# Layer-1 norm factors: folds 1 and 2 of the Newton iteration moved from GpSimd to the Vector engine, with the first chunk's late steps rescheduled

A Trainium2 kernel in raw Bass, reviewed for correctness before it was run.

## The reference

~~~python
import numpy as np
import jax
import jax.numpy as jnp
def _softmax(x, axis=-1):
    return jax.nn.softmax(x, axis=axis)
def _gelu(x):
    return jax.nn.gelu(x, approximate=True)
def _silu(x):
    return jax.nn.silu(x)
def _sigmoid(x):
    return jax.nn.sigmoid(x)
def _layernorm(x, axis=-1, eps=1e-05):
    m = jnp.mean(x, axis=axis, keepdims=True)
    v = jnp.var(x, axis=axis, keepdims=True)
    return (x - m) / jnp.sqrt(v + eps)
def _scatter_add(tgt, idx, src, axis=0):
    return tgt.at[idx].add(src)
def _segment_sum(src, seg, n):
    return jax.ops.segment_sum(src, seg, n)
kernel_name = 'mk_adj_preln_d2_adj_r2_9b021c'
def setup_inputs(seed: int=0):
    np.random.seed(seed)
    _w = jnp.asarray
    def _rec_inputs():
        import jax
        import jax.numpy as jnp
        _gk = jax.random.key(seed)
        x = -0.0005207 + 1.001 * jax.random.normal(jax.random.fold_in(_gk, 1), (8192, 128), jnp.float32)
        _a = jax.random.bernoulli(jax.random.fold_in(_gk, 2), 0.00195312, (8192, 8192))
        _a = jnp.logical_or(_a, jnp.swapaxes(_a, -1, -2))
        _a = jnp.logical_or(_a, jnp.eye(8192, dtype=bool))
        adj = _a.astype(jnp.int32)
        return (x, adj)
    x, adj = _rec_inputs()
    def _L0_gnn_setup():
        import jax, jax.numpy as jnp
        import numpy as np
        N = 4096
        F_IN = 128
        F_OUT = 128
        ALPHA = 0.2
        NEG_BIG = -9000000000000000.0
        key = jax.random.key(seed)
        k1, k2, k3, k4 = jax.random.split(key, 4)
        h = jax.random.normal(k1, (N, F_IN), dtype=jnp.float32)
        adj = jax.random.randint(k2, (N, N), 0, 2, dtype=jnp.int32)
        W = jax.random.normal(k3, (F_IN, F_OUT), dtype=jnp.float32) * (1.414 / np.sqrt(F_IN))
        a = jax.random.normal(k4, (2 * F_OUT, 1), dtype=jnp.float32) * (1.414 / np.sqrt(2 * F_OUT))
        return {'h': h, 'adj': adj, 'W': W, 'a': a}
    _L0_gnn_all = _L0_gnn_setup()
    _L0_gnn_in = {k: v for k, v in _L0_gnn_all.items() if k in ('W', 'a')}
    del _L0_gnn_all
    def _L1_gnn_setup():
        import jax, jax.numpy as jnp
        import numpy as np
        N, D, H = (4096, 128, 128)
        KEEP_RATIO = 0.5
        TEMP = 1.0
        COS_EPS = 0.0001
        NEG = -9000000000000000.0
        def _cos_normalize(x):
            n = jnp.linalg.norm(x, axis=-1, keepdims=True)
            return x / jnp.maximum(n, COS_EPS)
        key = jax.random.key(seed)
        k1, k2, k3, k4 = jax.random.split(key, 4)
        features = jax.random.normal(k1, (N, D), dtype=jnp.float32)
        adj = jax.random.randint(k2, (N, N), 0, 2, dtype=jnp.int32)
        Wq = jax.random.normal(k3, (H, D), dtype=jnp.float32) * 0.001
        Wk = jax.random.normal(k4, (H, D), dtype=jnp.float32) * 0.001
        return {'features': features, 'adj': adj, 'Wq': Wq, 'Wk': Wk}
    _L1_gnn_all = _L1_gnn_setup()
    _L1_gnn_in = {k: v for k, v in _L1_gnn_all.items() if k in ('Wq', 'Wk')}
    del _L1_gnn_all
    return {'x': x, 'adj': adj, 'L0_gnn_W': _L0_gnn_in['W'], 'L0_gnn_a': _L0_gnn_in['a'], 'L1_gnn_Wq': _L1_gnn_in['Wq'], 'L1_gnn_Wk': _L1_gnn_in['Wk']}
def reference(x, adj, L0_gnn_W, L0_gnn_a, L1_gnn_Wq, L1_gnn_Wk):
    import jax
    import jax.numpy as jnp
    def _L0_gnn_ref(h, adj, W, a):
        import jax, jax.numpy as jnp
        import numpy as np
        N = 4096
        F_IN = 128
        F_OUT = 128
        ALPHA = 0.2
        NEG_BIG = -9000000000000000.0
        wh = h @ W
        wh1 = wh @ a[:F_OUT, :]
        wh2 = wh @ a[F_OUT:, :]
        e = wh1 + wh2.T
        e = jnp.where(e > 0, e, ALPHA * e)
        e = jnp.where(adj > 0, e, NEG_BIG)
        attention = jax.nn.softmax(e, axis=-1)
        h_prime = attention @ wh
        return jax.nn.elu(h_prime)
    def _L1_gnn_ref(features, adj, Wq, Wk):
        import jax, jax.numpy as jnp
        import numpy as np
        N, D, H = (4096, 128, 128)
        KEEP_RATIO = 0.5
        TEMP = 1.0
        COS_EPS = 0.0001
        NEG = -9000000000000000.0
        def _cos_normalize(x):
            n = jnp.linalg.norm(x, axis=-1, keepdims=True)
            return x / jnp.maximum(n, COS_EPS)
        Qn = _cos_normalize(features @ Wq.T)
        Kn = _cos_normalize(features @ Wk.T)
        raw_att = Kn @ Qn.T
        att = jnp.where(adj > 0, raw_att, NEG) * TEMP
        att = jax.nn.softmax(att, axis=1)
        prop_fea = att @ features
        adj_mask = (jnp.sum(adj, axis=1) > 0).astype(features.dtype)[:, None]
        prop_fea = adj_mask * prop_fea + (1.0 - adj_mask) * features
        return (1.0 - KEEP_RATIO) * prop_fea + KEEP_RATIO * features
    h = jnp.maximum(_layernorm(x, axis=-1), 0.0)
    x = x + _L0_gnn_ref(h, adj, L0_gnn_W, L0_gnn_a)
    h = jnp.maximum(_layernorm(x, axis=-1), 0.0)
    x = x + _L1_gnn_ref(h, adj, L1_gnn_Wq, L1_gnn_Wk)
    return x
_drawn_inputs = setup_inputs
def setup_inputs(seed=0):
    import zlib
    import numpy as np
    out = dict(_drawn_inputs(seed))
    spreads = {}
    factors = {}
    for name, (base, spread) in spreads.items():
        noise = np.random.default_rng([zlib.crc32(name.encode()), seed]).standard_normal(out[name].shape)
        drawn = base * np.exp(spread * noise) if base else spread * noise
        out[name] = jnp.asarray(drawn.astype(out[name].dtype))
    for name, factor in factors.items():
        out[name] = (out[name] * factor).astype(out[name].dtype)
    return out
~~~

## The kernel before

This version passed the check below.

Parts that the change does not touch are left out, as marked.

~~~python
import numpy as np
import concourse.bass as bass
from concourse import mybir
from contextlib import ExitStack
F32, F16, I32 = mybir.dt.float32, mybir.dt.float16, mybir.dt.int32
ALU = mybir.AluOpType
ACT = mybir.ActivationFunctionType
AX = mybir.AxisListType
N, D, P = 8192, 128, 128
T = N // P
IW = 512
NI = N // IW
NJ = T // 2
STEP = 2048
RING = 4
RING0 = 8
LAG = 3
C0 = 1024
NC0 = N // C0
IT0 = C0 // P
U0 = T // (STEP // C0)
G0 = U0 // RING0
IT1 = IW // P
G1 = T // (STEP // IW) // RING
LINE = 8
HALF = D + LINE
VW = D + 2
UW = 2 * D + 2
US = HALF + D
UH = LINE - 2
TG = T // 4
X_GROUPS = (0, 2, 4, 8, 12, TG)
LEAD = 7
ZD = 2
EPS = 1e-5
ALPHA = 0.2
LIFT = 10.0
LIFT_V = 4.0
BELOW = 1.0 - 2.0 ** -11
EMPTY = 2.0 ** -110
COS_EPS = 1e-4
ZT = 4
ZR = 4
TINY = 1e-30
LIFT_H = 64.0
W_TOP = 4096.0
EARLY = 5
LATE = 12
FOLDS = (0, 16, 48, T)
ROOT_STEPS = 15
ROOT_GUESS = 0x5F3759DF
LN = ("diff", "total", "m2", "dsq", "between", "var", "rstd", "nbias")
EPI0 = ("den", "neg", "elu", "x1", "stats") + LN + ("hi", "lo")
EPI1 = ("some", "max", "recip", "scale", "keep", "kept", "lows", "y")
def graph_layers(nc, x, adj, w, wt, a, wqk, wkq, out):
    ctx = ExitStack()
    with ctx:
        def sb(name, shape, dt=F32):
            return ctx.enter_context(nc.sbuf_tensor(name, shape, dt))
        def sem(name):
            return ctx.enter_context(nc.semaphore(name))
        a_rows = nc.dram_tensor("a_rows", [T, P], F32, kind="Internal").ap()
        x1_dram = nc.dram_tensor("x1_dram", [P, N], F32, kind="Internal").ap()
        k_rows = nc.dram_tensor("k_rows", [T, P], F32, kind="Internal").ap()
# ... lines 65 to 128 left out
        bank = ctx.enter_context(nc.psum_tensor("bank", [P, 8, 512], F32))
# ... lines 130 to 174 left out
        s_wtop = sem("weight_tops_ready")
        s_wk = sem("weight_split_step")
        s_nh = sem("last_h_half_ready")
        s_sh = sem("last_h_half_split")
        s_ht = sem("ht_ready")
        s_hc = sem("ht_copied")
        s_qk = sem("qk_ready")
        s_sq = sem("squares_ready")
        s_hs = sem("half_sums_ready")
        s_red = sem("norm_sums_ready")
        s_guess = sem("root_guess_step")
        s_nf = sem("norm_factors_step")
        s_tr = sem("key_factors_transposed")
        s_rr = sem("key_factor_rows_copied")
        s_rw = sem("key_factor_rows_written")
        s_rk = sem("key_factors_in")
        s_kt = sem("keys_ready")
        s_ks = sem("keys_scaled")
        s_hi = sem("keys_high")
        s_lo = sem("keys_low")
        s_s = sem("scores_ready")
        s_e = sem("exp_ready")
        s_m = sem("masked")
        s_ph = sem("high_ready")
        s_pl = sem("low_ready")
# ... lines 200 to 236 left out
            return ring[:, k, :].bitcast(dt) if dt != F32 else ring[:, k, :]
        def words0(k):
            return slot(k).rearrange("p (b j n) -> p b j n", b=2, j=2)
        def weights0(k, part):
            return slot(k, F16).rearrange("p (b j n s) -> p b j n s", b=2, j=2, s=2)[:, :, :, :, 1 - part]
        def chunks0(chunk):
            for c in range(NC0):
                chunk(c, c % 2)
        def chunks1(chunk):
            for i in range(NI):
                chunk(i, i % 2)
        SN0 = NC0 * G0
        ROOT_READY = {FOLDS[b] // 4: ROOT_STEPS * b + 13 for b in range(len(FOLDS) - 1)}
        @block.sync
        def _(sp):
            def load_x(i):
                q = slice(X_GROUPS[i] * IW, X_GROUPS[i + 1] * IW)
                sp.dma_start(xs[:, q], x[:, q]).then_inc(s_x[i], 16)
            load_x(0)
            load_x(1)
            sp.dma_start(w_ext[:, 0:D], w).then_inc(s_w, 16)
            sp.dma_start(wt_sb[:, :], wt).then_inc(s_w, 16)
            sp.dma_start(a_sb[:, :], a).then_inc(s_w, 16)
            sp.dma_start(wqk_sb[:, :], wqk).then_inc(s_w, 16)
            for i in range(2, len(X_GROUPS) - 1):
# ... lines 262 to 301 left out
            sp.wait_ge(s_rr, 1)
            sp.dma_start(k_rows[0:FOLDS[1], :], k_row_sb).then_inc(s_rw, 16)
            sp.wait_ge(s_rw, 16)
            sp.wait_ge(s_p, NC0 * U0)
            sp.dma_start(e_t, k_rows.rearrange("t p -> (t p)")[0:IW].rearrange("(o n) -> o n", o=1)
                         .to_broadcast([P, IW])).then_inc(s_rk, 16)
            def chunk1(i, par):
# ... lines 309 to 315 left out
                if first:
                    for g in range(1, G1):
                        group(g)
                    sp.wait_ge(s_rr, 2)
                    sp.dma_start(k_rows[FOLDS[1]:T, :], k_rows_sb[FOLDS[1]:T, :]).then_inc(s_rw, 16)
                else:
                    with sp.Fori(0, G1 - 1) as h:
# ... lines 323 to 325 left out
        def _(pool):
            nc.gpsimd.memset(ident[:, :], 0.0).then_inc(s_ident, 1)
            pool.wait_ge(s_ident, 1)
            nc.gpsimd.affine_select(out=ident[:, :], in_=ident[:, :], compare_op=ALU.not_equal, fill=1.0,
                                    base=0, pattern=[[-1, P]], channel_multiplier=1).then_inc(s_ident, 1)
            pool.wait_ge(s_ident, 2)
            nc.gpsimd.tensor_copy(ident16[:, :], ident[:, :]).then_inc(s_ident, 1)
            nc.gpsimd.memset(empty_w[:, :], EMPTY).then_inc(s_const, 1)
            nc.gpsimd.memset(u_tiles[:, :, UH + D:HALF], 1.0).then_inc(s_const, 1)
            for g in range(TG):
                pool.wait_ge(s_stat, len(LN) * (g // 4 + 1))
                if g >= 2:
                    pool.wait_ge(s_h1t, g - 1)
                t = 4 * g + 3
                nc.gpsimd.tensor_scalar(h_ring[:, g % 2, 3 * P:4 * P], xs[:, t * P:(t + 1) * P],
                                        rstd[:, t:t + 1], nbias[:, t:t + 1], ALU.mult, ALU.add).then_inc(s_h1p, 1)
            pool.wait_ge(s_ab, 5)
            nc.gpsimd.partition_all_reduce(ab_top[:, :], ab_max[:, :], P, bass.bass_isa.ReduceOp.max).then_inc(s_top, 1)
            pool.wait_ge(s_wsum, 2)
            nc.gpsimd.partition_all_reduce(w_scale[:, 2:4], w_scale[:, 0:2], P,
                                           bass.bass_isa.ReduceOp.max).then_inc(s_wtop, 1)
            def factors(b):
                cols = slice(FOLDS[b], FOLDS[b + 1])
                x, y, t = norms[:, :, cols], small[:, 0:2, cols], small[:, 2:4, cols]
                done = ROOT_STEPS * b
                pool.wait_ge(s_guess, 3 * b + 3)
                nc.gpsimd.tensor_scalar(x, x, -0.5, None, ALU.mult).then_inc(s_nf, 1)
                for turn in range(3):
                    pool.wait_ge(s_nf, done + 4 * turn + 1)
                    nc.gpsimd.tensor_tensor(t, y, y, ALU.mult).then_inc(s_nf, 1)
                    pool.wait_ge(s_nf, done + 4 * turn + 2)
                    nc.gpsimd.tensor_tensor(t, t, x, ALU.mult).then_inc(s_nf, 1)
                    pool.wait_ge(s_nf, done + 4 * turn + 3)
                    nc.gpsimd.tensor_scalar(t, t, 1.5, None, ALU.add).then_inc(s_nf, 1)
                    pool.wait_ge(s_nf, done + 4 * turn + 4)
                    if turn < 2:
                        nc.gpsimd.tensor_tensor(y, t, y, ALU.mult).then_inc(s_nf, 1)
                    else:
                        nc.gpsimd.tensor_tensor(q_scale[:, cols], t[:, 0, :], y[:, 0, :], ALU.mult).then_inc(s_nf, 1)
                        nc.gpsimd.tensor_tensor(k_scale[:, cols], t[:, 1, :], y[:, 1, :], ALU.mult).then_inc(s_nf, 1)
                pool.wait_ge(s_nf, done + 14)
                nc.gpsimd.tensor_scalar(k_scale[:, cols], k_scale[:, cols], w_scale[:, 1:2], None, ALU.mult).then_inc(s_nf, 1)
            def half_sums(g):
                pool.wait_ge(s_sq, g + 1)
                if g >= 2:
                    pool.wait_ge(s_red, g - 1)
                pairs = sq_ring[:, g % 2, :].rearrange("p (v f) -> p v f", f=D)
                nc.gpsimd.tensor_tensor(half_ring[:, g % 2, :].rearrange("p (v f) -> p v f", f=D // 2),
                                        pairs[:, :, 0:D // 2], pairs[:, :, D // 2:D], ALU.add).then_inc(s_hs, 1)
            for g in range(LATE):
                half_sums(g)
                if g == FOLDS[1] // 4 - 1:
                    factors(0)
            factors(1)
            factors(2)
        @block.scalar
        def _(act):
            act.wait_ge(s_wa, 1)
            nc.scalar.activation(w_ext[:, D:VW], bank[:, 7, 0:2], ACT.Copy).then_inc(s_wa_sb, 1)
            def copy_h1t(g, start=False):
                act.wait_ge(s_h1t, g + 1)
                if not start:
                    act.wait_ge(s_wh, g - 1)
                nc.scalar.activation(ht_ring[:, g % 2, :], bank[:, g % 2, :], ACT.Relu,
                                     accum_out=h_sums[:, g:g + 1]).then_inc(s_h1c, 1)
            def evac1(g):
                act.wait_ge(s_wh, g + 1)
# ... lines 393 to 396 left out
            def root1(q):
                act.wait_ge(s_stat, len(LN) * q + LN.index("var") + 1)
                nc.scalar.activation(small[:, 4, 16 * q:16 * q + 16], small[:, 3, 16 * q:16 * q + 16],
                                     ACT.Sqrt).then_inc(s_sd, 1)
            def norm1_third(g):
                act.wait_ge(s_stat, len(LN) * (g // 4 + 1))
                act.wait_ge(s_h1t, g - 1)
                t = 4 * g + 2
# ... lines 405 to 451 left out
            def sizes():
                act.wait_ge(s_w, 64)
                nc.scalar.activation(w_tmp[:, 0:2 * D], wqk_sb[:, :], ACT.Abs, accum_out=w_scale[:, 0:1]).then_inc(s_wsum, 1)
                act.wait_ge(s_m0, 1)
                nc.scalar.activation(m_sb[:, :], bank[:, 7, 0:D], ACT.Copy).then_inc(s_wk, 1)
                nc.scalar.activation(w_tmp[:, 2 * D:3 * D], bank[:, 7, 0:D], ACT.Abs, accum_out=w_scale[:, 1:2]).then_inc(s_wsum, 1)
            def preset(par):
                for i in range(3):
# ... lines 460 to 515 left out
            act.wait_ge(s_x1w, 16 * (NC0 - 1))
            def square(g):
                act.wait_ge(s_qk, g + 1)
                if g > LATE:
# ... lines 520 to 522 left out
                nc.scalar.activation(squares(g), qk_banks(g), ACT.Square).then_inc(s_sq, 1)
            def key_high(i):
                act.wait_ge(s_ks, i + 1)
                nc.scalar.activation(k_buf[:, 0, i * IW:(i + 1) * IW], e_t, ACT.Copy).then_inc(s_hi, 1)
            def load_factors(i):
                act.wait_ge(s_lo, i)
                act.wait_ge(s_rw, 16 if i * IT1 < FOLDS[1] else 32)
                row = k_rows.rearrange("t p -> (t p)")[i * IW:(i + 1) * IW].rearrange("(o n) -> o n", o=1)
                act.dma_start(e_t, row.to_broadcast([P, IW])).then_inc(s_rk, 16)
            def normalised_half(half):
                if half == 0:
                    act.wait_ge(s_ev, len(EPI0) * (NC0 - 1) + EPI0.index("nbias") + 1)
                    act.nop(nofuse=True)
                for it in range(half * IT0 // 2, (half + 1) * IT0 // 2):
                    t = (NC0 - 1) * IT0 + it
                    ins = nc.scalar.activation(h_buf[:, it * P:(it + 1) * P], xs[:, t * P:(t + 1) * P],
                                               ACT.Relu, bias=nbias[:, t:t + 1], scale=rstd[:, t:t + 1])
                ins.then_inc(s_nh, 1)
            quotient, exponential, ln_root, _ = epilogue(NC0 - 1, 1)
            for g in range(EARLY):
                square(g)
            nc.scalar.activation(warm[:, :], ident[:, 0:1], ACT.Exp)
            quotient()
            square(5)
            exponential()
            nc.scalar.activation(warm[:, :], ident[:, 0:1], ACT.Sqrt)
            square(6)
            square(7)
            square(8)
            ln_root()
            nc.scalar.activation(warm[:, :], ident[:, 0:1], ACT.Exp)
            square(9)
            key_high(0)
            square(10)
            square(11)
            normalised_half(0)
            normalised_half(1)
            def exps(n, k, halves=(0, 1)):
                for hf in halves:
                    act.wait_ge(s_s, 2 * n + hf + 1)
                    for m in range(2):
                        j = 4 * (n % (T // 4)) + 2 * hf + m
                        ins = nc.scalar.activation(p_ring[:, k, (2 * hf + m) * IW:(2 * hf + m + 1) * IW],
                                                   bank[:, 2 * hf + m, :], ACT.Exp, scale=q_scale[:, j:j + 1])
                    ins.then_inc(s_e, 1)
            def high_part(n, k):
                act.wait_ge(s_m, n + 1)
                nc.scalar.activation(hl_buf[:, 0, k, :], p_ring[:, k, :], ACT.Copy).then_inc(s_ph, 1)
            def epilogue1(i, par):
# ... lines 572 to 594 left out
            def chunk1(i, par):
                first = isinstance(i, int) and i == 0
                parts, ahead = {}, {}
                if not first:
                    quotient, store = epilogue1(i - 1, 1 - par)
                    parts = {(0, 2): lambda: key_high(i + 1), (1, 1): quotient, (2, 1): store, (2, 2): lambda: residual(i),
                             (2, 3): lambda: load_factors(i + 2), (3, 1): lambda: h_again(i)}
                    if i + 1 >= NI:
                        parts.pop((0, 2))
                    if i + 2 >= NI:
                        parts.pop((2, 3))
                else:
                    ahead = {1: lambda: square(12), 2: lambda: square(13), 4: lambda: square(14), 6: lambda: square(15)}
                    parts = {(0, 2): lambda: load_factors(1), (2, 2): lambda: key_high(1),
                             (3, 1): lambda: load_factors(2), (3, 2): lambda: residual(0), (3, 3): lambda: h_again(0)}
                for g in range(G1):
                    for k in range(RING):
                        n = RING * (G1 * i + g) + k
                        if n in ROOT_READY:
                            act.wait_ge(s_nf, ROOT_READY[n])
                        exps(n, k)
                        if n in ahead:
                            ahead[n]()
                        if not (first and g == k == 0):
                            high_part(n - 1, (k - 1) % RING)
                        if (g, k) in parts:
                            parts[g, k]()
            chunks1(chunk1)
            high_part(NI * RING * G1 - 1, RING - 1)
            for part in epilogue1(NI - 1, 1):
                part()
            act.wait_ge(s_out, 16 * NI)
        @block.vector
        def _(dve):
            V = nc.vector
            def variance(stats, lo, hi, at, done):
                me, mo = stats[:, lo:hi, 1], stats[:, lo:hi, 4]
                qe, qo = stats[:, lo:hi, 2], stats[:, lo:hi, 5]
                diff, total, sq, var = (small[:, i, lo:hi] for i in range(4))
                V.tensor_tensor(diff, me, mo, ALU.subtract).then_inc(done, 1)
                V.tensor_tensor(total, me, mo, ALU.add).then_inc(done, 1)
                V.tensor_tensor(sq, qe, qo, ALU.add).then_inc(done, 1)
                dve.wait_ge(done, at("m2"))
                V.tensor_tensor(var, diff, diff, ALU.mult).then_inc(done, 1)
                dve.wait_ge(done, at("dsq"))
                V.tensor_scalar(var, var, 0.25, EPS, ALU.mult, ALU.add).then_inc(done, 1)
                dve.wait_ge(done, at("between"))
                V.scalar_tensor_tensor(var, sq, 1.0 / D, var, ALU.mult, ALU.add).then_inc(done, 1)
            def scale_bias(lo, hi, at, done, first=0):
                tiles = slice(first + lo, first + hi)
                V.reciprocal(rstd[:, tiles], small[:, 4, lo:hi]).then_inc(done, 1)
                dve.wait_ge(done, at("rstd"))
                V.scalar_tensor_tensor(nbias[:, tiles], small[:, 1, lo:hi], -0.5, rstd[:, tiles],
                                       ALU.mult, ALU.mult).then_inc(done, 1)
            def norm1(g):
                if g >= 2:
# ... lines 651 to 674 left out
            quarter_scales(0)
            dve.wait_ge(s_stat, len(LN))
            norm1(0)
            norm1(1)
            for g in range(4, LEAD):
                statistics(g)
            for g in range(TG - 2):
                q = g // 4 + 1
                if g % 4 == 2 and q < 4:
                    dve.wait_ge(s_stat, len(LN) * (q + 1))
                norm1(g + 2)
                if g % 4 == 1 and q < 4:
# ... lines 687 to 690 left out
            dve.wait_ge(s_whc, T // 4)
            V.tensor_scalar(ab_col[:, 0, :], v0[:, :, D], 1.0 - ALPHA, None, ALU.mult).then_inc(s_ab, 1)
            V.tensor_scalar(ab_col[:, 1, :], v0[:, :, D + 1], ALPHA - 1.0, None, ALU.mult).then_inc(s_ab, 1)
            V.reduce_max(ab_max[:, 2:3], v0[:, :, D + 1], AX.X).then_inc(s_ab, 1)
            dve.wait_ge(s_ab, 2)
# ... lines 696 to 701 left out
            top_a, top_nb, top_b = (ab_top[:, i:i + 1] for i in range(3))
            V.tensor_scalar(ab_col[:, 0, :], ab_col[:, 0, :], top_nb, None, ALU.min).then_inc(s_ab, 1)
            V.tensor_tensor(shift[:, 0:1], top_a, top_nb, ALU.min).then_inc(s_ab, 1)
            V.tensor_scalar(th_col[:, :], ab_col[:, 1, :], top_a, None, ALU.min).then_inc(s_ab, 1)
            V.tensor_scalar(f_col[:, :], ab_col[:, 1, :], top_a, 0.0, ALU.subtract, ALU.max).then_inc(s_ab, 1)
            V.scalar_tensor_tensor(shift[:, 2:3], top_b, ALPHA - 1.0, top_a, ALU.mult, ALU.subtract).then_inc(s_ab, 1)
            dve.wait_ge(s_ab, 9)
            V.tensor_scalar(shift[:, 1:2], shift[:, 0:1], -1.0, LIFT, ALU.mult, ALU.add).then_inc(s_ab, 1)
            dve.wait_ge(s_ab, 11)
            V.tensor_tensor(f_col[:, :], f_col[:, :], v0[:, :, D + 1], ALU.add).then_inc(s_ab, 1)
            dve.wait_ge(s_ab, 12)
            V.scalar_tensor_tensor(shift[:, 3:4], shift[:, 2:3], 0.0, top_b, ALU.max, ALU.add).then_inc(s_ab, 1)
            dve.wait_ge(s_ab, 15)
            V.tensor_scalar(shift[:, 4:5], shift[:, 3:4], -1.0, LIFT_V, ALU.mult, ALU.add).then_inc(s_ab, 1)
            def split_words(word, x, done, first):
                halves = word.bitcast(F16).rearrange("p (n s) -> p n s", s=2)
                V.tensor_scalar(halves[:, :, 1], x, BELOW, None, ALU.mult).then_inc(done, 1)
                dve.wait_ge(done, first)
                V.tensor_tensor(halves[:, :, 0], x, halves[:, :, 1], ALU.subtract).then_inc(done, 1)
            dve.wait_ge(s_atc, 1)
            split_words(row_word, at_sb, s_word, 1)
# ... lines 723 to 735 left out
            def epilogue(c, par):
# ... lines 737 to 743 left out
                def negative():
                    dve.wait_ge(s_free, c + 1)
                    V.tensor_scalar(e_buf, z_buf, 0.0, None, ALU.min).then_inc(s_ev, 1)
                def elu():
                    dve.wait_ge(s_ea, 3 * c + 1)
                    V.scalar_tensor_tensor(z_buf, z_buf, 0.0, e_buf, ALU.max, ALU.add).then_inc(s_ev, 1)
                def residual():
                    dve.wait_ge(s_ev, at("elu"))
                    x1 = xs[:, bass.ds(c * C0, C0)]
                    V.scalar_tensor_tensor(x1, z_buf, -1.0, x1, ALU.add, ALU.add).then_inc(s_ev, 1)
                def moments():
                    dve.wait_ge(s_ev, at("x1"))
# ... lines 756 to 774 left out
                return denominators, negative, elu, residual, moments, spreads, scales, split_high, split_low
            def copy_ht(g):
                if g == 0:
                    dve.wait_ge(s_x1w, 16 * (NC0 - 1))
# ... lines 779 to 782 left out
            def split_weights():
# ... lines 784 to 794 left out
                for src, tmp, col in ((wqk_sb, 0, 4), (m_sb, 2 * D, 5)):
                    n = src.shape[1]
                    V.scalar_tensor_tensor(w_tmp16[:, 2 * tmp + n:2 * tmp + 2 * n], src[:, :], w_scale[:, col:col + 1],
                                           w_tmp16[:, 2 * tmp:2 * tmp + n], ALU.mult, ALU.subtract).then_inc(s_wk, 1)
                V.tensor_tensor(w_scale[:, 1:2], w_scale[:, 4:5], w_scale[:, 4:5], ALU.mult).then_inc(s_wk, 1)
                dve.wait_ge(s_wk, 8)
                V.tensor_scalar(w_scale[:, 0:1], w_scale[:, 1:2], (LIFT_H * COS_EPS) ** 2, None, ALU.mult).then_inc(s_wk, 1)
                dve.wait_ge(s_wk, 9)
                V.tensor_copy(wqk_sb[:, :], w_tmp16[:, 0:4 * D].bitcast(F32)).then_inc(s_wk, 1)
                V.tensor_copy(m_sb[:, :], w_tmp16[:, 4 * D:6 * D].bitcast(F32)).then_inc(s_wk, 1)
                V.tensor_tensor(w_scale[:, 1:2], w_scale[:, 1:2], w_scale[:, 3:4], ALU.mult).then_inc(s_wk, 1)
            def chunk(c, par):
                first = isinstance(c, int) and c == 0
# ... lines 808 to 837 left out
            chunks0(chunk)
            def norm_sums(g):
                if g < LATE:
                    dve.wait_ge(s_hs, g + 1)
                    src = half_ring[:, g % 2, :]
                else:
                    dve.wait_ge(s_sq, g + 1)
                    src = squares(g)
                V.reduce_sum(norms[:, :, 4 * g:4 * g + 4].rearrange("p s t -> p t s"),
                             src.rearrange("p (t s f) -> p t s f", t=4, s=2), AX.X).then_inc(s_red, 1)
            def guess(b):
                cols = slice(FOLDS[b], FOLDS[b + 1])
                x, y, t = norms[:, :, cols], small[:, 0:2, cols], small[:, 2:4, cols]
                dve.wait_ge(s_red, FOLDS[b + 1] // 4)
                V.tensor_scalar(x, x, w_scale[:, 0:1], None, ALU.max).then_inc(s_guess, 1)
                dve.wait_ge(s_guess, 3 * b + 1)
                V.tensor_scalar(t.bitcast(I32), x.bitcast(I32), 1, None, ALU.logical_shift_right).then_inc(s_guess, 1)
                dve.wait_ge(s_guess, 3 * b + 2)
                V.tensor_scalar(y.bitcast(I32), t.bitcast(I32), -1, ROOT_GUESS, ALU.mult, ALU.add).then_inc(s_guess, 1)
            def copy_rows(b):
                dve.wait_ge(s_tr, b + 1)
                if b == 0:
                    V.tensor_copy(k_row_sb, bank[0:FOLDS[1], 2, 0:P]).then_inc(s_rr, 1)
                else:
                    V.tensor_copy(k_rows_sb, bank[0:T, 7, 0:P]).then_inc(s_rr, 1)
            def key_scaled(i):
                dve.wait_ge(s_kt, i + 1)
                dve.wait_ge(s_rk, 16 * (i + 1))
                V.tensor_tensor(e_t, key_bank(i), e_t, ALU.mult).then_inc(s_ks, 1)
            def key_low(i):
                dve.wait_ge(s_hi, i + 1)
                V.tensor_tensor(k_buf[:, 1, i * IW:(i + 1) * IW], e_t, k_buf[:, 0, i * IW:(i + 1) * IW],
                                ALU.subtract).then_inc(s_lo, 1)
            def split_half(half):
                tiles = slice((NC0 - 1) * IT0 + half * IT0 // 2, (NC0 - 1) * IT0 + (half + 1) * IT0 // 2)
                h4 = h_buf[:, half * IW:(half + 1) * IW].rearrange("p (t f) -> p t f", f=D)
# ... lines 874 to 896 left out
            copy_ht(9)
            norm_sums(5)
            moments()
            copy_ht(10)
            spreads()
            norm_sums(6)
            key_scaled(0)
            copy_ht(11)
            scales()
            norm_sums(7)
            key_low(0)
            norm_sums(8)
            dve.wait_ge(s_nh, 1)
            copy_ht(12)
            split_half(0)
            copy_ht(13)
            dve.wait_ge(s_nh, 2)
            split_half(1)
            norm_sums(9)
            copy_ht(14)
            copy_ht(15)
            norm_sums(10)
            norm_sums(11)
            guess(1)
            def mask(n, k, turn):
                dve.wait_ge(s_e, 2 * n + 2)
                dve.wait_ge(s_adj[k], 16 * (SN0 + turn + 1))
                V.scalar_tensor_tensor(p_ring[:, k, :], adj_ring[:, k, :], 0.0, p_ring[:, k, :],
                                       ALU.is_gt, ALU.mult).then_inc(s_m, 1)
            def low_part(n, k):
                dve.wait_ge(s_ph, n + 1)
                V.tensor_tensor(hl_buf[:, 1, k, :], p_ring[:, k, :], hl_buf[:, 0, k, :],
                                ALU.subtract).then_inc(s_pl, 1)
            def epilogue1(i, par):
                at = lambda step: len(EPI1) * i + EPI1.index(step) + 1
                s = bank[:, 4 + 2 * par:6 + 2 * par, D:D + UW + 1:UW]
                c4 = lambda row: den[:, row, 0:IT1]
                c22 = lambda row: c4(row).rearrange("p (b n) -> p b n", b=2)
                def factors():
                    dve.wait_ge(s_pv, RING * G1 * (i + 1))
                    V.tensor_scalar(c22(1), s, 0.0, 0.5 / LIFT_H, ALU.is_gt, ALU.mult).then_inc(s_fv, 1)
                    V.tensor_scalar(c22(0), s, TINY, None, ALU.max).then_inc(s_fv, 1)
                    dve.wait_ge(s_fv, at("max"))
                    V.reciprocal(c4(2), c4(0)).then_inc(s_fv, 1)
                    dve.wait_ge(s_fv, at("recip"))
                    V.tensor_tensor(c4(3), c4(2), c4(1), ALU.mult).then_inc(s_fv, 1)
                    V.tensor_scalar(c4(0), c4(1), -1.0, 1.0 / LIFT_H, ALU.mult, ALU.add).then_inc(s_fv, 1)
                def kept():
                    dve.wait_ge(s_fv, at("keep"))
# ... lines 946 to 955 left out
                def total():
# ... lines 957 to 963 left out
                    dve.wait_ge(s_fv, at("lows"))
                    V.tensor_tensor(e_y, e_y, e_t, ALU.add).then_inc(s_fv, 1)
                return factors, kept, total
            def chunk1(i, par):
                first = isinstance(i, int) and i == 0
                parts = {}
                if not first:
                    some, kept, total = epilogue1(i - 1, 1 - par)
                    parts = {(0, 1): lambda: key_scaled(i + 1), (0, 2): lambda: key_low(i + 1), (0, 3): some, (1, 1): kept,
                             (1, 3): total}
                    if i + 1 >= NI:
                        parts.pop((0, 1))
                        parts.pop((0, 2))
                else:
                    def last_sums():
                        norm_sums(15)
                        guess(2)
                    parts = {(0, 1): lambda: norm_sums(12), (0, 2): lambda: norm_sums(13), (1, 0): lambda: norm_sums(14),
                             (1, 2): last_sums, (2, 1): lambda: key_scaled(1),
                             (2, 3): lambda: key_low(1), (3, 0): lambda: copy_rows(1)}
                for g in range(G1):
                    for k in range(RING):
                        turn = G1 * i + g
                        n = RING * turn + k
                        mask(n, k, turn)
                        if not (first and g == k == 0):
                            low_part(n - 1, (k - 1) % RING)
                        if (g, k) in parts:
                            parts[g, k]()
            chunks1(chunk1)
            low_part(NI * RING * G1 - 1, RING - 1)
            for part in epilogue1(NI - 1, 1):
                part()
        @block.tensor
        def _(pe):
# ... lines 999 to 1001 left out
            pe.wait_ge(s_ident, 2)
            def transpose(dst, src, done):
                for k in range(4):
                    f = slice(k * P, (k + 1) * P)
                    ins = nc.tensor.transpose(dst[:, f], src[:, f], ident[:, :])
                ins.then_inc(done, 1)
            def t1(g, r, start=False):
                pe.wait_ge(s_h1, g + 1)
# ... lines 1010 to 1048 left out
            parts = ((0, 0), (0, 1), (1, 0))
            def t2(g):
                if g < 14:
                    pe.wait_ge(s_ev, len(EPI0) * (g // 2) + EPI0.index("lo") + 1)
                else:
                    pe.wait_ge(s_sh, 2 * (g - 13))
# ... lines 1055 to 1062 left out
                ins.then_inc(s_ht, 1)
            def qk(g):
                pe.wait_ge(s_hc, g + 1 if g < LATE else NI)
                if g == 0:
                    pe.wait_ge(s_wk, 12)
# ... lines 1068 to 1072 left out
                    pe.wait_ge(s_rr, 1)
                elif g < LATE:
                    pe.wait_ge(s_sq, g - 1)
                elif g > LATE:
                    pe.wait_ge(s_sq, g)
                for k in range(4):
                    for x, (hs, ws) in enumerate(parts):
                        ins = mm(qk_banks(g)[:, k * 2 * D:(k + 1) * 2 * D],
                                 q_buf[:, hs, g * IW + k * P:g * IW + (k + 1) * P], wqk16[:, ws, :],
                                 start=(x == 0), stop=(x == 2))
                ins.then_inc(s_qk, 1)
            def transpose_factors(b):
                pe.wait_ge(s_nf, ROOT_STEPS * (b + 1))
                if b == 0:
                    dst = bank[0:FOLDS[1], 2, 0:P]
                    ins = nc.tensor.transpose(dst, k_scale[:, 0:FOLDS[1]], ident[:, :])
                else:
                    ins = nc.tensor.transpose(bank[0:T, 7, 0:P], k_scale[:, :], ident[:, :])
                ins.then_inc(s_tr, 1)
            def keys(i):
                if i >= 3:
                    pe.wait_ge(s_fv, len(EPI1) * (i - 3) + EPI1.index("lows") + 1)
                elif i == 2:
                    pe.wait_ge(s_ks, 2)
                elif i == 1:
                    pe.wait_ge(s_sq, NI)
                for x, (hs, ms) in enumerate(parts):
                    ins = mm(key_bank(i), m16[:, ms, :], q_buf[:, hs, i * IW:(i + 1) * IW], start=(x == 0), stop=(x == 2))
                ins.then_inc(s_kt, 1)
            def chunk(c, par):
# ... lines 1103 to 1183 left out
            def values(i, q, k, par, head=False, tail=False):
                n = RING * G1 * i + q
                pe.wait_ge(s_pl, n + 1)
                for m in range(4):
                    j = 4 * q + m
                    for it in range(IT1):
                        f = slice(m * IW + it * P, m * IW + (it + 1) * P)
                        if it % 2 == 0:
                            v = u_buf[:, bass.ds(j * US + UH, UW)]
                            mm(acc1_wide(par, it), hl_buf[:, 0, k, f], v, start=head and m == 0, stop=False,
                               skip_group_check=True)
                        for ps, us in parts[2:] if it % 2 == 0 else parts:
                            o = acc1(par, it)[:, 0:D + 1 - us]
                            v = u_buf[:, bass.ds(j * US + (UH, HALF)[us], D + 1 - us)]
                            ins = mm(o, hl_buf[:, ps, k, f], v, start=False,
                                     stop=tail and m == 3 and (ps, us) == (1, 0), skip_group_check=True)
                ins.then_inc(s_pv, 1)
            def chunk1(i, par):
                first = isinstance(i, int) and i == 0
                if 1 <= i <= NI - 2:
                    keys(i + 1)
                pe.wait_ge(s_lo, i + 1)
                late = {0: ((t2, 14), (t2, 15)), 1: ((qk, 12),), 2: ((qk, 13),), 4: ((qk, 14),), 6: ((qk, 15),),
                        8: ((keys, 1),), 11: ((transpose_factors, 2),)} if first else {}
                def unit(q):
                    scores(i, q // RING, q % RING, first and q == 0)
                    if q == LAG and 1 <= i <= NI - 2:
                        pe.wait_ge(s_ks, i + 2)
                    if q >= LAG:
                        values(i, q - LAG, (q - LAG) % RING, par, head=(q == LAG))
                    elif not first:
                        values(i - 1, RING * G1 - LAG + q, RING - LAG + q, 1 - par, tail=(q == LAG - 1))
                    if q in late:
                        for step, which in late[q]:
                            step(which)
                if first:
# ... lines 1220 to 1231 left out
def kernel(x, adj, L0_gnn_W, L0_gnn_a, L1_gnn_Wq, L1_gnn_Wk):
# ... lines 1233 to 1247 left out
    args = [nc.dram_tensor(n, v.shape, mybir.dt.from_np(v.dtype), kind="ExternalInput").ap() for n, v in arrays.items()]
    args.append(nc.dram_tensor("out", (P, N), F32, kind="ExternalOutput").ap())
# ... lines 1250 to 1254 left out
~~~

## The change

The inverse-norm Newton iteration for tiles 16 to 63 moves from GpSimd to the Vector engine, where fused `scalar_tensor_tensor` steps cut a fold to 11 instructions counted by a new semaphore `s_nv`. GpSimd keeps only the first fold. Layer 1 can start sooner because the second half of the last normalisation, its split, its transposes and the last four query/key groups are spread over the units of the first chunk. The late projections, squares, sums, factors and key steps are staggered so that each engine finds its input ready.

~~~diff
--- before.py
+++ after.py
@@ -47,8 +47,9 @@
 EARLY = 5
 LATE = 12
 FOLDS = (0, 16, 48, T)
 ROOT_STEPS = 15
+NEWTON_STEPS = 11
 ROOT_GUESS = 0x5F3759DF
 LN = ("diff", "total", "m2", "dsq", "between", "var", "rstd", "nbias")
 EPI0 = ("den", "neg", "elu", "x1", "stats") + LN + ("hi", "lo")
 EPI1 = ("some", "max", "recip", "scale", "keep", "kept", "lows", "y")
@@ -183,8 +184,9 @@
         s_hs = sem("half_sums_ready")
         s_red = sem("norm_sums_ready")
         s_guess = sem("root_guess_step")
         s_nf = sem("norm_factors_step")
+        s_nv = sem("norm_factors_vector_step")
         s_tr = sem("key_factors_transposed")
         s_rr = sem("key_factor_rows_copied")
         s_rw = sem("key_factor_rows_written")
         s_rk = sem("key_factors_in")
@@ -245,9 +247,9 @@
         def chunks1(chunk):
             for i in range(NI):
                 chunk(i, i % 2)
         SN0 = NC0 * G0
-        ROOT_READY = {FOLDS[b] // 4: ROOT_STEPS * b + 13 for b in range(len(FOLDS) - 1)}
+        ROOT_READY = {FOLDS[b] // 4: (s_nf, 13) if b == 0 else (s_nv, NEWTON_STEPS * b - 2) for b in range(len(FOLDS) - 1)}
         @block.sync
         def _(sp):
             def load_x(i):
                 q = slice(X_GROUPS[i] * IW, X_GROUPS[i + 1] * IW)
@@ -343,28 +345,27 @@
             nc.gpsimd.partition_all_reduce(ab_top[:, :], ab_max[:, :], P, bass.bass_isa.ReduceOp.max).then_inc(s_top, 1)
             pool.wait_ge(s_wsum, 2)
             nc.gpsimd.partition_all_reduce(w_scale[:, 2:4], w_scale[:, 0:2], P,
                                            bass.bass_isa.ReduceOp.max).then_inc(s_wtop, 1)
-            def factors(b):
-                cols = slice(FOLDS[b], FOLDS[b + 1])
+            def first_factors():
+                cols = slice(FOLDS[0], FOLDS[1])
                 x, y, t = norms[:, :, cols], small[:, 0:2, cols], small[:, 2:4, cols]
-                done = ROOT_STEPS * b
-                pool.wait_ge(s_guess, 3 * b + 3)
+                pool.wait_ge(s_guess, 3)
                 nc.gpsimd.tensor_scalar(x, x, -0.5, None, ALU.mult).then_inc(s_nf, 1)
                 for turn in range(3):
-                    pool.wait_ge(s_nf, done + 4 * turn + 1)
+                    pool.wait_ge(s_nf, 4 * turn + 1)
                     nc.gpsimd.tensor_tensor(t, y, y, ALU.mult).then_inc(s_nf, 1)
-                    pool.wait_ge(s_nf, done + 4 * turn + 2)
+                    pool.wait_ge(s_nf, 4 * turn + 2)
                     nc.gpsimd.tensor_tensor(t, t, x, ALU.mult).then_inc(s_nf, 1)
-                    pool.wait_ge(s_nf, done + 4 * turn + 3)
+                    pool.wait_ge(s_nf, 4 * turn + 3)
                     nc.gpsimd.tensor_scalar(t, t, 1.5, None, ALU.add).then_inc(s_nf, 1)
-                    pool.wait_ge(s_nf, done + 4 * turn + 4)
+                    pool.wait_ge(s_nf, 4 * turn + 4)
                     if turn < 2:
                         nc.gpsimd.tensor_tensor(y, t, y, ALU.mult).then_inc(s_nf, 1)
                     else:
                         nc.gpsimd.tensor_tensor(q_scale[:, cols], t[:, 0, :], y[:, 0, :], ALU.mult).then_inc(s_nf, 1)
                         nc.gpsimd.tensor_tensor(k_scale[:, cols], t[:, 1, :], y[:, 1, :], ALU.mult).then_inc(s_nf, 1)
-                pool.wait_ge(s_nf, done + 14)
+                pool.wait_ge(s_nf, 14)
                 nc.gpsimd.tensor_scalar(k_scale[:, cols], k_scale[:, cols], w_scale[:, 1:2], None, ALU.mult).then_inc(s_nf, 1)
             def half_sums(g):
                 pool.wait_ge(s_sq, g + 1)
                 if g >= 2:
@@ -374,11 +375,9 @@
                                         pairs[:, :, 0:D // 2], pairs[:, :, D // 2:D], ALU.add).then_inc(s_hs, 1)
             for g in range(LATE):
                 half_sums(g)
                 if g == FOLDS[1] // 4 - 1:
-                    factors(0)
-            factors(1)
-            factors(2)
+                    first_factors()
         @block.scalar
         def _(act):
             act.wait_ge(s_wa, 1)
             nc.scalar.activation(w_ext[:, D:VW], bank[:, 7, 0:2], ACT.Copy).then_inc(s_wa_sb, 1)
@@ -548,16 +547,15 @@
             nc.scalar.activation(warm[:, :], ident[:, 0:1], ACT.Sqrt)
             square(6)
             square(7)
             square(8)
+            square(9)
             ln_root()
             nc.scalar.activation(warm[:, :], ident[:, 0:1], ACT.Exp)
-            square(9)
             key_high(0)
             square(10)
             square(11)
             normalised_half(0)
-            normalised_half(1)
             def exps(n, k, halves=(0, 1)):
                 for hf in halves:
                     act.wait_ge(s_s, 2 * n + hf + 1)
                     for m in range(2):
@@ -603,16 +601,17 @@
                         parts.pop((0, 2))
                     if i + 2 >= NI:
                         parts.pop((2, 3))
                 else:
-                    ahead = {1: lambda: square(12), 2: lambda: square(13), 4: lambda: square(14), 6: lambda: square(15)}
-                    parts = {(0, 2): lambda: load_factors(1), (2, 2): lambda: key_high(1),
+                    ahead = {0: lambda: normalised_half(1), 5: lambda: square(12), 6: lambda: square(13),
+                             7: lambda: square(14), 8: lambda: square(15)}
+                    parts = {(0, 2): lambda: load_factors(1), (3, 0): lambda: key_high(1),
                              (3, 1): lambda: load_factors(2), (3, 2): lambda: residual(0), (3, 3): lambda: h_again(0)}
                 for g in range(G1):
                     for k in range(RING):
                         n = RING * (G1 * i + g) + k
                         if n in ROOT_READY:
-                            act.wait_ge(s_nf, ROOT_READY[n])
+                            act.wait_ge(*ROOT_READY[n])
                         exps(n, k)
                         if n in ahead:
                             ahead[n]()
                         if not (first and g == k == 0):
@@ -853,8 +852,27 @@
                 dve.wait_ge(s_guess, 3 * b + 1)
                 V.tensor_scalar(t.bitcast(I32), x.bitcast(I32), 1, None, ALU.logical_shift_right).then_inc(s_guess, 1)
                 dve.wait_ge(s_guess, 3 * b + 2)
                 V.tensor_scalar(y.bitcast(I32), t.bitcast(I32), -1, ROOT_GUESS, ALU.mult, ALU.add).then_inc(s_guess, 1)
+            def factors(b):
+                cols = slice(FOLDS[b], FOLDS[b + 1])
+                x, y, t = norms[:, :, cols], small[:, 0:2, cols], small[:, 2:4, cols]
+                done = NEWTON_STEPS * (b - 1)
+                dve.wait_ge(s_guess, 3 * b + 3)
+                for turn in range(3):
+                    if turn > 0:
+                        dve.wait_ge(s_nv, done + 3 * turn)
+                    V.scalar_tensor_tensor(t, y, -0.5, y, ALU.mult, ALU.mult).then_inc(s_nv, 1)
+                    dve.wait_ge(s_nv, done + 3 * turn + 1)
+                    V.tensor_tensor(t, t, x, ALU.mult).then_inc(s_nv, 1)
+                    dve.wait_ge(s_nv, done + 3 * turn + 2)
+                    if turn < 2:
+                        V.scalar_tensor_tensor(y, t, 1.5, y, ALU.add, ALU.mult).then_inc(s_nv, 1)
+                    else:
+                        V.scalar_tensor_tensor(q_scale[:, cols], t[:, 0, :], 1.5, y[:, 0, :], ALU.add, ALU.mult).then_inc(s_nv, 1)
+                        V.scalar_tensor_tensor(k_scale[:, cols], t[:, 1, :], 1.5, y[:, 1, :], ALU.add, ALU.mult).then_inc(s_nv, 1)
+                dve.wait_ge(s_nv, done + 10)
+                V.tensor_scalar(k_scale[:, cols], k_scale[:, cols], w_scale[:, 1:2], None, ALU.mult).then_inc(s_nv, 1)
             def copy_rows(b):
                 dve.wait_ge(s_tr, b + 1)
                 if b == 0:
                     V.tensor_copy(k_row_sb, bank[0:FOLDS[1], 2, 0:P]).then_inc(s_rr, 1)
@@ -905,20 +923,15 @@
             scales()
             norm_sums(7)
             key_low(0)
             norm_sums(8)
+            norm_sums(9)
+            norm_sums(10)
             dve.wait_ge(s_nh, 1)
             copy_ht(12)
             split_half(0)
             copy_ht(13)
-            dve.wait_ge(s_nh, 2)
-            split_half(1)
-            norm_sums(9)
-            copy_ht(14)
-            copy_ht(15)
-            norm_sums(10)
             norm_sums(11)
-            guess(1)
             def mask(n, k, turn):
                 dve.wait_ge(s_e, 2 * n + 2)
                 dve.wait_ge(s_adj[k], 16 * (SN0 + turn + 1))
                 V.scalar_tensor_tensor(p_ring[:, k, :], adj_ring[:, k, :], 0.0, p_ring[:, k, :],
@@ -974,14 +987,21 @@
                     if i + 1 >= NI:
                         parts.pop((0, 1))
                         parts.pop((0, 2))
                 else:
+                    def last_split():
+                        dve.wait_ge(s_nh, 2)
+                        split_half(1)
+                        copy_ht(14)
+                        guess(1)
+                        copy_ht(15)
                     def last_sums():
                         norm_sums(15)
                         guess(2)
-                    parts = {(0, 1): lambda: norm_sums(12), (0, 2): lambda: norm_sums(13), (1, 0): lambda: norm_sums(14),
-                             (1, 2): last_sums, (2, 1): lambda: key_scaled(1),
-                             (2, 3): lambda: key_low(1), (3, 0): lambda: copy_rows(1)}
+                    parts = {(0, 0): last_split, (0, 2): lambda: factors(1), (1, 2): lambda: norm_sums(12),
+                             (1, 3): lambda: norm_sums(13), (2, 0): lambda: norm_sums(14), (2, 1): last_sums,
+                             (2, 2): lambda: factors(2), (2, 3): lambda: key_scaled(1),
+                             (3, 1): lambda: key_low(1), (3, 2): lambda: copy_rows(1)}
                 for g in range(G1):
                     for k in range(RING):
                         turn = G1 * i + g
                         n = RING * turn + k
@@ -1081,13 +1101,14 @@
                                  q_buf[:, hs, g * IW + k * P:g * IW + (k + 1) * P], wqk16[:, ws, :],
                                  start=(x == 0), stop=(x == 2))
                 ins.then_inc(s_qk, 1)
             def transpose_factors(b):
-                pe.wait_ge(s_nf, ROOT_STEPS * (b + 1))
                 if b == 0:
+                    pe.wait_ge(s_nf, ROOT_STEPS)
                     dst = bank[0:FOLDS[1], 2, 0:P]
                     ins = nc.tensor.transpose(dst, k_scale[:, 0:FOLDS[1]], ident[:, :])
                 else:
+                    pe.wait_ge(s_nv, NEWTON_STEPS * b)
                     ins = nc.tensor.transpose(bank[0:T, 7, 0:P], k_scale[:, :], ident[:, :])
                 ins.then_inc(s_tr, 1)
             def keys(i):
                 if i >= 3:
@@ -1202,10 +1223,10 @@
                 first = isinstance(i, int) and i == 0
                 if 1 <= i <= NI - 2:
                     keys(i + 1)
                 pe.wait_ge(s_lo, i + 1)
-                late = {0: ((t2, 14), (t2, 15)), 1: ((qk, 12),), 2: ((qk, 13),), 4: ((qk, 14),), 6: ((qk, 15),),
-                        8: ((keys, 1),), 11: ((transpose_factors, 2),)} if first else {}
+                late = {0: ((t2, 14),), 1: ((t2, 15),), 4: ((qk, 12),), 5: ((qk, 13),), 6: ((qk, 14),), 7: ((qk, 15),),
+                        9: ((keys, 1),), 11: ((transpose_factors, 2),)} if first else {}
                 def unit(q):
                     scores(i, q // RING, q % RING, first and q == 0)
                     if q == LAG and 1 <= i <= NI - 2:
                         pe.wait_ge(s_ks, i + 2)
~~~

## The check

The check is the build for the chip, then a run in the instruction-level simulator with its race detector on. The run must end, and the outputs must be finite and agree with the reference within bounds. The ways it can end:

A. it passes
B. a data race: two accesses to the same memory (SBUF, PSUM or DRAM) that nothing orders, a PSUM bank conflict among them
C. a semaphore race: a wait that different increments can meet, or an increment or clear that is not ordered with a wait and can change what the wait sees
D. deadlock or hang: instructions wait on each other for ever, whether the build finds the cycle, the simulator stops, or the run times out
E. NaN or inf turns up in an output or on the way
F. wrong values: finite, but they differ from the reference by more than the check allows
G. a read of memory that was never written or still holds another tile's data, or an access out of bounds
H. the build refuses the kernel: no space, an operand or instruction that the hardware rules do not allow, or a check of the builder such as low-precision accumulation
I. the chip stops the program with an error

## The review, before the run

**Newton counts (safe).** `factors(b)` increments `s_nv` 3 + 3 + 4 + 1 = 11 times.
- `q_scale` is increment 9 of a fold. `NEWTON_STEPS * b - 2` gives 9 and 20, which is right for `done` = 0 and 11.
- The `done + 10` wait covers the raw `k_scale`.
- `transpose_factors(2)` waits for 22. Its fold-0 columns are covered by the earlier `s_nf` wait of 15 on PE.
- The algebra (-0.5·y²·x + 1.5)·y matches the old form, and every in-place step on `t` and `y` has a wait.

**Root readiness (safe).** `exps(4)` needs `factors(1)`, at DVE unit 2. `exps(12)` needs `factors(2)`, at DVE unit 10. Neither of those DVE units needs a later Act unit.

**Last half (safe as far as shown).**
- Act runs `normalised_half(1)` after `exps(0)`, and DVE `last_split` waits `s_nh` 2.
- `t2(14)` needs only `split_half(0)`. `t2(15)`, after PE unit 1's scores, needs `split_half(1)`.
- `copy_ht(15)` then completes, and `qk(12)` at q=4 waits for `s_hc` 16.
- `low_part(0)` still follows `copy_ht(15)`, so the first `values` cannot overtake it.
- Aliasing of `h_buf` with layer-1 buffers is not visible.

**Before the chunk (safe).** `square(9)` needs `copy_ht(9)`, `half_sums(7)` and `norm_sums(5)`, none of which waits for `ln_root`. The earlier `norm_sums(9)` and `norm_sums(10)` do not depend on `copy_ht(12)`. The old order already had `qk(11)` finish before that copy.

**Keys and rows (safe).**
- `square(15)` is at unit 8, `keys(1)` at 9, `key_scaled(1)` at 11, `key_high(1)` at 12 and `key_low(1)` at 13.
- Act's `load_factors(2)` at 13 comes after `high_part(12)`, so DVE can reach `key_low(1)`.
- `copy_rows(1)` at 14 precedes the next chunk's use of bank 7, through `s_pl` 17.

**Late squares (least trust).** The new placing is `square(12..15)` at Act units 5, 6, 7, 8 and `norm_sums(12..15)` at DVE units 6, 7, 8, 9. Previously both sat at units 1, 2, 4, 6.

`square` has an `if g > LATE:` wait whose body is left out. The evidence points to a single late buffer:
- `half_sums` names `sq_ring[:, g % 2, :]` directly, while the late reader uses `squares(g)`. That suggests late groups live somewhere else.
- A guard that starts at the second late group fits one slot. Two slots would normally start at `LATE + 2`.
- PE's `elif g > LATE: pe.wait_ge(s_sq, g)` has the same single-slot shape.

The likely wait is therefore `s_red >= g`, meaning that `norm_sums(g - 1)` is done.

Trace unit 6 with that wait:
1. Act finishes `exps(6)`, then runs `ahead[6]`, which is `square(13)`. It needs `s_red` 13, so `norm_sums(12)`. `high_part(5)` comes after it in the Act loop.
2. DVE at n=6 runs `mask(6)`, then `low_part(5)`, which does `dve.wait_ge(s_ph, n + 1)`, that is `s_ph` 6. Only `high_part(5)` supplies it.
3. `norm_sums(12)` is `parts[(1, 2)]`, which DVE issues after `low_part(5)`.

Act waits for DVE's `norm_sums(12)`, DVE waits for Act's `high_part(5)`, and neither queue can pass its own wait. PE then stops too, because later scores and values need `s_e` and `s_pl`.

The old schedule avoided this. `square(13)` at unit 2 needed `norm_sums(12)` from DVE unit 1, and that unit needed nothing later than `high_part(0)` from Act unit 1.

If the late squares instead alternate between two slots with a wait of `g - 1`, `square(14)` at unit 7 needs `norm_sums(12)` from unit 6 and the schedule runs. That hidden wait decides the outcome. Any other risk would be an alias of `h_buf` with `hl_buf` or `p_ring`, exposed by the later `normalised_half(1)`.

Chances: A 0.24, B 0.06, C 0.01, D 0.65, E 0.005, F 0.02, G 0.005, H 0.01, I 0.00.

Forecast: D.

## The result

The version deadlocked.

~~~text
DeadlockException: Deadlock detected!
simulate(): machine quiescent with 48 timeline(s) still parked — deadlock:
  core 0 I-1194: parked on SemWait { wait: SyncWait { sync_type: semaphore, id: 180, ant_name: Some("masked"), wait_mode: sem_ge_imm, wait_value: Some(8), wait_reg: None }, receive_overhead_ns: 0 }
  core 0 I-22537: parked on DeviceAcquire { device: Engine { engine: PE, component: WAIT_STAGE }, role: OTHER, parts: DeviceParts { mask: 65535, mode: 0 } }
  core 0 I-22537: parked on SemWait { wait: SyncWait { sync_type: semaphore, id: 164, ant_name: Some("squares_ready"), wait_mode: sem_ge_imm, wait_value: Some(14), wait_reg: None }, receive_overhead_ns: 29 }
  core 0 I-22538: parked on DeviceAcquire { device: Engine { engine: PE, component: WAIT_STAGE }, role: OTHER, parts: DeviceParts { mask: 65535, mode: 0 } }
  core 0 I-22539: parked on DeviceAcquire { device: Engine { engine: PE, component: WAIT_STAGE }, role: OTHER, parts: DeviceParts { mask: 65535, mode: 0 } }
  core 0 I-22540: parked on DeviceAcquire { device: Engine { engine: PE, component: WAIT_STAGE }, role: OTHER, parts: DeviceParts { mask: 65535, mode: 0 } }
  core 0 I-22541: parked on DeviceAcquire { device: Engine { engine: PE, component: WAIT_STAGE }, role: OTHER, parts: DeviceParts { mask: 65535, mode: 0 } }
  core 0 I-22542: parked on DeviceAcquire { device: Engine { engine: PE, component: WAIT_STAGE }, role: OTHER, parts: DeviceParts { mask: 65535, mode: 0 } }
  core 0 I-22543: parked on DeviceAcquire { device: Engine { engine: PE, component: WAIT_STAGE }, role: OTHER, parts: DeviceParts { mask: 65535, mode: 0 } }
  core 0 I-22544: parked on DeviceAcquire { device: Engine { engine: PE, component: WAIT_STAGE }, role: OTHER, parts: DeviceParts { mask: 65535, mode: 0 } }
  core 0 I-22553: parked on DeviceAcquire { device: Engine { engine: PE, component: WAIT_STAGE }, role: OTHER, parts: DevicePa
~~~

## The repair

A later version passed the same check. Against the failing version:

~~~diff
--- before.py
+++ after.py
@@ -991,21 +991,21 @@
                     def last_split():
                         dve.wait_ge(s_nh, 2)
                         split_half(1)
                         copy_ht(14)
                         guess(1)
                         copy_ht(15)
                     def last_sums():
                         norm_sums(15)
                         guess(2)
-                    parts = {(0, 0): last_split, (0, 2): lambda: factors(1), (1, 2): lambda: norm_sums(12),
-                             (1, 3): lambda: norm_sums(13), (2, 0): lambda: norm_sums(14), (2, 1): last_sums,
-                             (2, 2): lambda: factors(2), (2, 3): lambda: key_scaled(1),
+                    parts = {(0, 0): last_split, (0, 2): lambda: factors(1), (1, 1): lambda: norm_sums(12),
+                             (1, 2): lambda: norm_sums(13), (1, 3): lambda: norm_sums(14), (2, 0): last_sums,
+                             (2, 1): lambda: factors(2), (2, 3): lambda: key_scaled(1),
                              (3, 1): lambda: key_low(1), (3, 2): lambda: copy_rows(1)}
                 for g in range(G1):
                     for k in range(RING):
                         turn = G1 * i + g
                         n = RING * turn + k
                         mask(n, k, turn)
                         if not (first and g == k == 0):
                             low_part(n - 1, (k - 1) % RING)
                         if (g, k) in parts:
~~~

## Why

**The fault.** The change gives the late squares and their sums places in the first chunk that wait on each other. Units are numbered n = 4·g + k.

- On Act, `ahead` puts `square(12)` to `square(15)` at units 5, 6, 7 and 8.
- On DVE, `parts` puts `norm_sums(12)` at `(1, 2)`, unit 6. `norm_sums(13)` and `norm_sums(14)` are at units 7 and 8, and `last_sums`, with `norm_sums(15)`, at unit 9.

The order at unit 6, engine by engine:

1. Act runs `exps(6)`, then `ahead[6]`, which is `square(13)`, then `high_part(5)`.
2. DVE runs `mask(6)`, then `low_part(5)`, then `norm_sums(12)`.

`square` has a guard `if g > LATE:` whose body is left out. If that body waits for the sums of the previous group, `square(13)` waits for `norm_sums(12)`. DVE has that step behind `low_part(5)`, whose `dve.wait_ge(s_ph, n + 1)` wants 6. Only `high_part(5)` makes `s_ph` 6, and Act has it behind `square(13)`. The ring is closed.

**How the message fits.**

- PE is parked on `squares_ready` at 14. Of the lines shown, `qk` with `pe.wait_ge(s_sq, g)` gives that value for g = 14, which `late` puts at unit 6.
- `qk(13)` comes earlier in PE's order and waits for 13. So `square(12)` ran and `square(13)` did not.
- `square(13)`'s visible wait, `s_qk` at 14, is met by `qk(13)`. PE also passed `scores` and `values` of unit 6. What remains to hold Act is the hidden guard.
- The waiter on `masked` at 8 needs `mask(7)`. DVE has that behind `low_part(5)`, so `s_m` stays at 7. The waiter cannot be Act's `high_part(7)`, since Act has not passed `square(13)`. A reload of the mask ring in the omitted lines of the sync block is the likely one.
- PE and the `masked` waiter only follow; they are not in the ring.

**Why the old order ran.** The sums of group g − 1 always sat at an earlier unit than the square of group g: 1 before 2, 2 before 4, 4 before 6. In the failing version the pairs coincide, at 6, 7 and 8.

**The repair.** `norm_sums(12)`, `(13)` and `(14)` move to `(1, 1)`, `(1, 2)` and `(1, 3)`, units 5, 6 and 7. Each now stands one unit before the square that needs it.

At unit 5, DVE's `low_part(4)` needs Act's `high_part(4)`. That stands behind `square(12)`, which needs no sums of its own unit. `norm_sums(12)` then finds `s_sq` at 13, and `square(13)` can go. This removes the ring itself.

All three moves are needed. With only the first, `square(14)` and `norm_sums(13)` would meet in the same way at unit 7; with only the first two, `square(15)` and `norm_sums(14)` would meet at unit 8 (not run).

Moving `last_sums` to `(2, 0)` and `factors(2)` to `(2, 1)` has no part in the cure. No square follows `norm_sums(15)`, and `factors(2)` at unit 10 was already ahead of the wait at unit 12 (not run).

The new Newton code, `s_nv`, `ROOT_READY` and the split of `normalised_half` are unchanged by the repair and played no part.

**Not settled.** The guard's text is not printed, and the message breaks off before any entry that can be tied to Act or DVE. That the guard waits on `s_red` rests on the parked value 14 and on a repair that moves only DVE steps.

## On a chip

It would hang on a chip too, because the waits are in the program and Act and DVE, which form the ring, each work through their own queue in order. The Trainium skill's page "PSUM — Partial Sum Buffer" calls the ScalarE and VectorE queues strict FIFO, and "Debugging Trainium Hangs" gives an unsatisfiable set of semaphore waits as a cause of hangs, so the run would end in the execution timeout (not run).

## The review in hindsight

The review was right in letter and cause. The deciding step was to infer the hidden wait from its neighbours ("A guard that starts at the second late group fits one slot"), and then to write out unit 6 on both engines in code order: `square(13)` before `high_part(5)` on Act, `low_part(5)` before `norm_sums(12)` on DVE. It also said that two slots would let the schedule run. The parked wait for `squares_ready` 14 settles that question, since with two slots and a wait of `g - 1`, `square(13)` would need only `norm_sums(11)`, which DVE issues before the chunk, and would not have been held.

One detail was off: "PE then stops too, because later scores and values need `s_e` and `s_pl`". PE stopped sooner, inside unit 6, at `qk(14)` and its `pe.wait_ge(s_sq, g)`. The review had quoted that line as evidence for the single slot but did not follow it with g = 14. This does not alter the ring.

## What to carry to other kernels

When steps of two in-order engines are moved to new slots of a software pipeline, write each engine's full order within one trip, including the fixed steps around the moved ones. A producer in the same trip as its consumer on another engine can deadlock if a fixed handshake between the two engines stands after the consumer and before the producer. Check the buffer-reuse waits as well as the data waits: here the late squares stayed before their sums, but each next square came in the same unit as the sums it had to wait for.
